# A change to a kernel

A Trainium2 kernel in raw Bass. Each change is traced through the code before it is run; then its result is given, and at the end why.

## The inputs

From the reference program:

~~~python
kernel_name = 'mk_xattn_ffn_d1_seqx_r4_da2e3f'
~~~

The reference program's inputs, by name, type and shape:

~~~text
x: float32 [4, 512, 256]
ctx_1024: float32 [4, 512, 256]
L0_xattn_Wq: float32 [256, 256]
L0_xattn_bq: float32 [256]
L0_xattn_Wk: float32 [256, 256]
L0_xattn_bk: float32 [256]
L0_xattn_Wv: float32 [256, 256]
L0_xattn_bv: float32 [256]
L0_xattn_Wg: float32 [256, 256]
L0_xattn_bg: float32 [256]
L0_xattn_Wo: float32 [256, 256]
L0_xattn_bo: float32 [256]
L0_ffn_gate_w: float32 [256, 8]
L0_ffn_base_wgu: float32 [256, 1408]
L0_ffn_base_wd: float32 [704, 256]
L0_ffn_exp_wgu: float32 [8, 256, 1408]
L0_ffn_exp_wd: float32 [8, 704, 256]
~~~

## The kernel

This version passes the check below. Parts that the changes do not touch are left out, as marked.

~~~python
from contextlib import ExitStack
import concourse.bass as bass
from concourse import mybir
F32 = mybir.dt.float32
F32R = mybir.dt.float32r
I32 = mybir.dt.int32
ALU = mybir.AluOpType
ACT = mybir.ActivationFunctionType
X = mybir.AxisListType.X
ds = bass.ds
P = 128
BATCH, NTOK, D = 4, 512, 256
T = BATCH * NTOK
KD = D // P
HEADS, HDIM = 16, 16
GH = HEADS // 2
SEG = 256
NSEG = T // SEG
UNITS = NSEG + BATCH
PAIRS = GH // 2
LN_EPS = 1e-5
F = 704
FB = 6
FSZ = [P] * (F // P) + [F % P]
E = 8
TOPK = 2
JOBS = T * TOPK // SEG + E - 1
COLS = 2 * (JOBS + 1)
ROWS = T + SEG
BIG = 3.0e38
def build(nc, x, ctx_in, Wq, bq, Wk, bk, Wv, bv, Wg, bg, Wo, bo, gate_w, base_wgu, base_wd,
# ... lines 32 to 35 left out
    out_seg = out[0:T, :].rearrange("(s p a) d -> s p (a d)", p=P, a=2)
    xn_seg = xn_tab[0:T, :].rearrange("(s p a) d -> s p (a d)", p=P, a=2)
    es = ExitStack()
    with es:
        def sb(name, shape, dt=F32, where=None):
            return (where or es).enter_context(nc.sbuf_tensor(name, shape, dt))
        def ps(name, shape=(P, 512), where=None):
            return (where or es).enter_context(nc.psum_tensor(name, list(shape), F32))
        starts = []
        def sem(name, start=0):
            made = es.enter_context(nc.semaphore(name))
            starts.append((made, start))
            return made
        def at(waited, count):
            return count + next(n for made, n in starts if made is waited)
        x_all = sb("x_all", [P, NSEG, 2 * D])
        ident = sb("ident", [P, P])
        headmask = sb("headmask", [P, GH])
# ... lines 54 to 59 stand in the diff
        wg_s = sb("wg_s", [P, KD, D])
        wo_s = sb("wo_s", [P, KD, D])
        gw_s = sb("gw_s", [P, KD, E])
        bias_s = sb("bias_s", [P, 3, 2])
# ... lines 64 to 66 left out
        gT = sb("gT", [P, UNITS * SEG])
        attn = sb("attn", [P, UNITS * SEG])
# ... lines 69 to 71 left out
        veps = [sb(f"veps{h}", [P, 2]) for h in range(2)]
        rstd = [sb(f"rstd{h}", [P, 2]) for h in range(2)]
        raw_gu0 = sb("raw_gu0", [P, KD, 2 * F])
        raw_d0 = sb("raw_d0", [P, FB, D])
        logits = sb("logits", [P, 2 * NSEG, E])
# ... lines 77 to 80 left out
        qT = sb("qT", [P, UNITS * SEG], where=early)
        kT = sb("kT", [P, UNITS * SEG], where=early)
        v_all = sb("v_all", [P, UNITS * 2, P], where=early)
        km = [sb(f"km{r}", [P, 2, SEG], where=early) for r in range(PAIRS)]
        qs = [sb(f"qs{h}", [P, SEG], where=early) for h in range(2)]
        vpad = [sb(f"vpad{h}", [P, 2, GH, P], where=early) for h in range(2)]
# ... lines 87 to 89 left out
        rsum = [sb(f"rsum{h}", [P, 2, GH], where=early) for h in range(2)]
        rinv = [sb(f"rinv{h}", [P, 2, GH], where=early) for h in range(2)]
        rexp = [sb(f"rexp{h}", [P, 2, GH, HDIM], where=early) for h in range(2)]
# ... lines 93 to 96 left out
        shared = ExitStack()
        x2h = sb("x2h", [P, NSEG, KD, SEG], F32R, where=shared)
        x2l = sb("x2l", [P, NSEG, KD, SEG], F32R, where=shared)
        shared.close()
# ... lines 101 to 117 left out
        NT = 2 * NSEG
        desc = sb("desc", [P, E])
        k256 = sb("k256", [P, T // SEG])
        jcol = sb("jcol", [1, JOBS + 1])
        rowid = sb("rowid", [P, TOPK, NT])
        spare = sb("spare", [P, JOBS + 1, 2])
        iota = sb("iota", [P, P])
        m1 = sb("m1", [P, TOPK, NT])
        eq = sb("eq", [P, NT, E])
        fi = sb("fi", [P, NT])
        sel = sb("sel", [P, TOPK, NT, E])
        l2 = sb("l2", [P, NT, E])
        wexp = sb("wexp", [P, 3, NT])
        wts = sb("wts", [P, TOPK, NT])
        member = sb("member", [P, NT, E])
        scan = [sb(f"scan{r}", [P, NT, E]) for r in range(2)]
        ntile = sb("ntile", [P, E, T // SEG])
        tiles = sb("tiles", [P, E])
        tend = [sb(f"tend{r}", [P, E]) for r in range(2)]
        pos = sb("pos", [P, NT, E])
        poss = sb("poss", [P, TOPK, NT])
        posi = sb("posi", [P, 3, TOPK, NT], I32)
        posf = sb("posf", [P, 2, TOPK, NT])
        jobe = sb("jobe", [1, JOBS + 1, E])
        jobf = sb("jobf", [1, JOBS + 1])
        jobi = sb("jobi", [1, JOBS + 1], I32)
# ... lines 144 to 149 left out
        zero = sb("zero", [P, 2, D])
        bank = [ps(f"bank{n}") for n in range(8)]
        ld_w = sem("ld_w")
# ... lines 153 to 156 left out
        consts = sem("consts")
        dv = sem("dv")
        gp = sem("gp")
        var_rdy = sem("var_rdy")
        rstd_rdy = sem("rstd_rdy")
        xn_rdy = sem("xn_rdy")
        xt_ps = sem("xt_ps", 2)
        ct_ps = sem("ct_ps", 2)
        xt_ev = sem("xt_ev", 1)
# ... lines 166 to 171 stand in the diff
        s_ps = sem("s_ps", 9)
        m_rdy = sem("m_rdy")
        p_rdy = sem("p_rdy", 4)
        t_ps = sem("t_ps", 3)
# ... lines 176 to 178 left out
        rt_ps = sem("rt_ps", 2)
# ... lines 180 to 184 left out
        x1_rdy = sem("x1_rdy", 2)
# ... lines 186 to 190 left out
        x2h_rdy, x2l_rdy = sem("x2h_rdy", 2), sem("x2l_rdy", 2)
        ld_gu = [sem(f"ld_gu{h}") for h in range(2)]
        ld_d = [sem(f"ld_d{h}") for h in range(2)]
        wh_rdy, wl_rdy = sem("wh_rdy"), sem("wl_rdy")
# ... lines 195 to 213 left out
        def alone(eng):
            eng.sem_inc(passed, 1)
        def view(t, *shape):
            pat = {2: "p (a b) -> p a b", 3: "p (a b c) -> p a b c"}[len(shape)]
            n = 1
            for k in shape:
                n *= k
# ... lines 221 to 226 stand in the diff
        @block.sync
        def _(sp):
            def load_ctx(s, h):
                sp.dma_start(ctx_s[h][:, :], ctx_seg[s]).then_inc(ld_c[h], 16)
# ... lines 231 to 236 stand in the diff
                    sp.sem_inc(made, start)
            with sp.Fori(1, NSEG // 2) as i:
                for h in range(2):
                    sp.wait_ge(ld_c[h], 16 * i)
                    alone(sp)
                    sp.wait_ge(ct_ps, at(ct_ps, 2 * i + (h - 1)))
                    load_ctx(2 * i + h, h)
            def load_gu(h, w):
                sp.dma_start(raw_gu[h][:, :, :], w.rearrange("(k p) f -> p k f", p=P)).then_inc(ld_gu[h], 16)
# ... lines 246 to 251 left out
            with sp.Fori(0, NSEG // 2) as i:
                for h in range(2):
                    sp.wait_ge(xn2_rdy, 2 * i + (h + 1))
                    alone(sp)
                    sp.wait_ge(xn2_st[h], at(xn2_st[h], 16 * i))
                    sp.dma_start(xn_seg[2 * i + h], xn[h][:, :, :].rearrange("p a d -> p (a d)")).then_inc(xn2_st[h], 16)
            sp.wait_ge(consts, 2)
            sp.dma_start(xn_tab[T:ROWS, :].rearrange("(a p) d -> p a d", a=2), zero[:, :, :]).then_inc(zero_st, 16)
            sp.dma_start(out[T:ROWS, :].rearrange("(a p) d -> p a d", a=2), zero[:, :, :]).then_inc(zero_st, 16)
            def expert_of(j):
                return ds(sp.value_load(jobi[0:1, ds(j, 1)], min_val=0, max_val=E - 1), 1)
            def expert_gu(j, h):
                sp.wait_ge(wl_rdy, FB * j)
                alone(sp)
                load_gu(h, exp_wgu[expert_of(j), :, :].rearrange("u k f -> (u k) f"))
            def expert_d(j, h):
                sp.wait_ge(wdl_rdy, FB * j)
                alone(sp)
                load_d(h, exp_wd[expert_of(j), :, :].rearrange("u k n -> (u k) n"))
            def store(s, h, n):
                sp.wait_ge(y_rdy, at(y_rdy, s + 1))
                alone(sp)
# ... lines 274 to 278 left out
            sp.wait_ge(wl_rdy, FB)
# ... lines 280 to 282 left out
            with sp.Fori(1, NSEG // 2 - 1) as i:
# ... lines 284 to 291 left out
            with sp.Fori(1, JOBS // 2) as i:
# ... lines 293 to 296 left out
            expert_d(JOBS - 1, 0)
            for h, n in enumerate((JOBS // 2 + 1, JOBS // 2)):
                sp.wait_ge(ld_gu[h], raw_loads(h, n))
# ... lines 300 to 303 left out
            for a in range(2):
                sp.wait_ge(scat[a], at(scat[a], 16 * JOBS))
            sp.wait_ge(zero_st, 32)
        @block.gpsimd
        def _(pool):
            n = [0]
            def step(ins):
                n[0] += 1
                ins.then_inc(gp, 1)
                pool.wait_ge(gp, n[0])
            step(pool.memset(ident[:, :], 0.0))
            step(pool.affine_select(out=ident[:, :], in_=ident[:, :], compare_op=ALU.not_equal, fill=1.0,
                                    base=0, pattern=[[-1, P]], channel_multiplier=1))
            step(pool.memset(headmask[:, :], 1.0))
            step(pool.affine_select(out=headmask[:, :], in_=headmask[:, :], compare_op=ALU.is_ge, fill=0.0,
                                    base=0, pattern=[[-HDIM, GH]], channel_multiplier=1))
# ... lines 320 to 325 stand in the diff
                                    base=0, pattern=[[1, P]], channel_multiplier=-1))
# ... lines 327 to 373 stand in the diff
            def token_low2(s, h):
                pool.wait_ge(x2h_rdy, at(x2h_rdy, s + 1))
                alone(pool)
# ... lines 377 to 397 stand in the diff
                pool.wait_ge(xn2_st[h], at(xn2_st[h], 16 * (NSEG // 2)))
            def gather(j, h):
                pool.wait_ge(tj_ps, at(tj_ps, j))
                alone(pool)
                pool.tensor_copy(slot_g[:, :], toki[:, ds(2 * j, 2)]).then_inc(sg_cp, 1)
                pool.wait_ge(sg_cp, j + 1)
                alone(pool)
                for a in range(2):
                    pool.indirect_dma_start(xg[h][:, a, :], None, xn_tab[:, :],
                                            bass.IndirectOffsetOnAxis(slot_g[:, a:a + 1], 0)).then_inc(gath[h][a], 16)
            def scatter(j, h, first=False):
                if not first:
                    for a in range(2):
                        pool.wait_ge(scat[a], 16 * j)
                    alone(pool)
                pool.tensor_copy(slot_s[:, :], toki[:, ds(2 * j, 2)]).then_inc(ss_cp, 1)
                pool.wait_ge(ss_cp, at(ss_cp, j + 1))
                pool.wait_ge(y_rdy, at(y_rdy, j + (NSEG + 1)))
                alone(pool)
                for a in range(2):
                    pool.indirect_dma_start(out[:, :], bass.IndirectOffsetOnAxis(slot_s[:, a:a + 1], 0),
                                            y_s[h][:, a, :], None, compute_op=ALU.add).then_inc(scat[a], 16)
            def expert_job(j, h, n, last=False, previous="job"):
                if not last:
# ... lines 422 to 425 left out
                if previous:
                    scatter(j - 1, 1 - h, first=previous == "first")
                if not last:
# ... lines 429 to 431 left out
            expert_job(0, 0, 1, previous=None)
            for h in range(2):
                pool.wait_ge(out_st[h], at(out_st[h], 16 * (NSEG // 2)))
            expert_job(1, 1, 1, previous="first")
            expert_job(2, 0, 2)
            with pool.Fori(1, JOBS // 2 - 1) as i:
                expert_job(2 * i + 1, 1, i + 1)
                expert_job(2 * i + 2, 0, i + 2)
            expert_job(JOBS - 2, 1, JOBS // 2)
            expert_job(JOBS - 1, 0, JOBS // 2 + 1, last=True)
            scatter(JOBS - 1, 0)
        @block.scalar
        def _(sc):
            loads = [(w_s[:, :, :], w.rearrange("(k p) o -> p k o", p=P)) for w_s, w in
                     ((wq_s, Wq), (wk_s, Wk), (wg_s, Wg), (wv_s, Wv), (wo_s, Wo), (gw_s, gate_w))]
            for n, b in enumerate((bq, bk, bg)):
                for ob in range(2):
                    loads.append((bias_s[:, n, ob:ob + 1], b[ob * P:(ob + 1) * P].rearrange("(p u) -> p u", u=1)))
# ... lines 450 to 456 stand in the diff
            def input_tile(s, h):
                sc.wait_ge(xt_ps, at(xt_ps, s + 1))
                sc.wait_ge(v_ps, at(v_ps, s - 1))
                sc.activation(xT[h][:, :, :], view(bank[0], KD, SEG), ACT.Copy).then_inc(xt_ev, 1)
            def projected(s):
                g0, g1 = ds(SEG * s, SEG), ds(T + P * s, P)
                sc.wait_ge(q_ps, s + 1)
                sc.activation(qT[:, g0], bank[2][:, 0:SEG], ACT.Identity, bias=bias_m[:, 0, 0:1], scale=0.25)
                sc.activation(qT[:, g1], bank[2][:, SEG:SEG + P], ACT.Identity, bias=bias_m[:, 0, 1:2],
                              scale=0.25).then_inc(q_ev, 1)
                sc.wait_ge(g_ps1, s + 1)
                sc.activation(gT[:, g0], bank[4][:, 0:SEG], ACT.Exp, bias=bias_m[:, 1, 0:1], scale=-1.0)
                sc.activation(gT[:, g1], bank[4][:, SEG:SEG + P], ACT.Exp, bias=bias_m[:, 1, 1:2],
                              scale=-1.0).then_inc(ge_ev, 1)
            input_tile(0, 0)
            with sc.Fori(0, NSEG // 2 - 1) as i:
# ... lines 473 to 478 left out
            def exps(g, h, hp):
                r = g % 2 if isinstance(g, int) else hp % 2
                sc.wait_ge(t_ps, at(t_ps, 2 * g - 2))
                for qb in range(2):
                    sc.wait_ge(m_rdy, 2 * g + (qb + 1))
                    for k in range(2):
                        last = sc.activation(prob[r][:, qb, k, :], view(bank[2 * r + qb], 2, SEG)[:, k, :],
                                             ACT.Exp, bias=nmax[r][:, qb, k:k + 1],
                                             accum_out=rsum[h][:, qb, 2 * hp + k:2 * hp + k + 1])
                    last.then_inc(p_rdy, 1)
            def evacuate(g, hp):
                r = hp % 2
# ... lines 491 to 493 left out
            def attend(i, last_units=False):
                for c in range(2 * PAIRS):
# ... lines 496 to 500 left out
                    if c % PAIRS == PAIRS - 1:
                        h = c // PAIRS
                        sc.wait_ge(rt_ps, at(rt_ps, 2 * i + (h + 1)))
# ... lines 504 to 514 left out
            def attention_tile(s, h):
                sc.wait_ge(xo_ps, at(xo_ps, s - 1))
                sc.activation(ag[h][:, 0:SEG], attn[:, ds(SEG * s, SEG)], ACT.Copy)
                sc.activation(ag[h][:, SEG:SEG + P], attn[:, ds(P * s + T, P)], ACT.Copy).then_inc(ag_rdy, 1)
            def tokens2(s, h):
# ... lines 520 to 523 left out
                sc.activation(x2h[:, ds(s, 1), :, :].rearrange("p u k t -> p (u k) t"),
                              view(bank[2 + h], KD, SEG), ACT.Copy).then_inc(x2h_rdy, 1)
            sc.wait_ge(gated, UNITS)
# ... lines 527 to 553 left out
            def weigh(j, h):
                sc.wait_ge(dn_ps, at(dn_ps, FB * j + FB * (NSEG + 1)))
                sc.wait_ge(ss_cp, at(ss_cp, j))
                for a in range(2):
                    ins = sc.activation(y_s[h][:, a, :], view(bank[4 + h], 2, D)[:, a, :], ACT.Copy,
                                        scale=tokf[:, 1, ds(2 * j + a, 1)])
                ins.then_inc(y_rdy, 1)
            def mlp(m, j=None, h=None, n=None, n_next=1, own=True, following=True, previous=True):
                for fb in range(FB):
                    silu(m, fb)
                    if fb:
                        act_high(m, fb - 1)
                    if j is None:
                        continue
                    if fb < 3 and own:
                        split_down(j, h, fb + 3)
                    if fb == 2 and previous:
                        weigh(j - 1, 1 - h)
                    if fb >= 3 and following:
                        if fb == 3:
                            sc.wait_ge(ld_d[1 - h], raw_loads(1 - h, n_next, 32))
                        split_down(j + 1, 1 - h, fb - 3)
                        if fb == 4:
                            token_high(j + 1, 1 - h)
                act_high(m, FB - 1)
            for s in range(2):
                mlp(s)
# ... lines 581 to 583 left out
            with sc.Fori(2, NSEG - 1) as s:
                mlp(s)
            mlp(NSEG - 1, -1, 1, own=False, previous=False)
            mlp(NSEG, 0, 0, n_next=1, previous=False)
            for h in range(2):
                sc.wait_ge(out_st[h], at(out_st[h], 16 * (NSEG // 2)))
            with sc.Fori(0, JOBS // 2 - 1) as i:
                mlp(2 * i + (NSEG + 1), 2 * i + 1, 1, n_next=i + 2)
                mlp(2 * i + (NSEG + 2), 2 * i + 2, 0, n_next=i + 2)
            mlp(NSEG + JOBS - 2, JOBS - 2, 1, n_next=JOBS // 2 + 1)
            mlp(NSEG + JOBS - 1, JOBS - 1, 0, following=False)
            weigh(JOBS - 1, 0)
# ... lines 596 to 602 stand in the diff
                        last = pe.transpose(dst[:, kd * SEG + a * P:kd * SEG + (a + 1) * P],
                                            src[:, a, kd * P:(kd + 1) * P], ident[:, :])
                return last
            def input_tiles(s, h, n):
# ... lines 607 to 612 left out
            def project(s, bk, w, src, done, free):
                pe.wait_ge(free, at(free, s))
                for n, (c0, t0) in enumerate(((0, 0), (SEG, P))):
                    for kd in range(KD):
                        last = pe.matmul(bank[bk][:, c0:c0 + SEG - t0], w[:, kd, n * P:(n + 1) * P],
                                         src[:, kd, t0:SEG], start=(kd == 0), stop=(kd == KD - 1))
                last.then_inc(done, 1)
            def projections(s, h):
                pe.wait_ge(xt_ev, at(xt_ev, s + 1))
                project(s, 2, wq_s, xT[h], q_ps, q_ev)
                project(s, 4, wg_s, xT[h], g_ps1, ge_ev)
                pe.wait_ge(ct_ev, at(ct_ev, s + 1))
                project(s, 3, wk_s, cT[h], k_ps, k_ev)
                pe.wait_ge(v_ev, at(v_ev, s))
                for a in range(2):
                    n = P if a == 0 else D
                    for kd in range(KD):
                        last = pe.matmul(bank[5][:, a * D:a * D + n], cT[h][:, kd, a * P:(a + 1) * P],
                                         wv_s[:, kd, 0:n], start=(kd == 0), stop=(kd == KD - 1))
                last.then_inc(v_ps, 1)
            input_tiles(0, 0, 1)
            with pe.Fori(0, NSEG // 2 - 1) as i:
# ... lines 635 to 640 left out
            def scores(g, u, h, hp):
                if hp == 0:
                    pe.wait_ge(qs_rdy, u + 1)
                pe.wait_ge(km_rdy, g + 1)
                for qb in range(2):
                    pe.wait_ge(p_rdy, at(p_rdy, 2 * g + (qb - 3)))
                    pe.matmul(bank[2 * (hp % 2) + qb][:, :], qs[h][:, qb * P:(qb + 1) * P],
                              km[hp][:, :, :].rearrange("p k t -> p (k t)"), start=True, stop=True).then_inc(s_ps, 1)
            def transpose_probs(g, hp):
                pe.wait_ge(p_rdy, at(p_rdy, 2 * g + 2))
                for k in range(2):
                    pe.wait_ge(pt_ev[k], at(pt_ev[k], g))
                    for kb in range(2):
                        for qb in range(2):
                            last = pe.transpose(bank[4 + k][:, kb * SEG + qb * P:kb * SEG + (qb + 1) * P],
                                                prob[hp % 2][:, qb, k, kb * P:(kb + 1) * P], ident[:, :])
                    last.then_inc(t_ps, 1)
            def values(g, u, h, hp):
                if hp == 0:
                    pe.wait_ge(vp_rdy, u + 1)
                    pe.wait_ge(o_ev, at(o_ev, u))
                for k in range(2):
                    pe.wait_ge(pt_ev[k], at(pt_ev[k], g + 1))
                    for kb in range(2):
                        last = pe.matmul(bank[6][:, 0:SEG], vpad[h][:, kb, 2 * hp + k, :], pT[hp % 2][k][:, kb, :],
                                         start=(hp == 0 and k == 0 and kb == 0),
                                         stop=(hp == PAIRS - 1 and k == 1 and kb == 1))
                last.then_inc(pv_ps, 1)
                if hp == PAIRS - 1:
                    pe.wait_ge(rexp_rdy, u + 1)
                    pe.wait_ge(rts_rdy, at(rts_rdy, u))
                    for qb in range(2):
                        last = pe.transpose(bank[7][:, qb * P:(qb + 1) * P],
                                            rexp[h][:, qb, :, :].rearrange("p g c -> p (g c)"), ident[:, :])
                    last.then_inc(rt_ps, 1)
            def attend(i, last_units=False):
                for c in range(2 * PAIRS):
                    g = 8 * i + c
                    if not (last_units and c + 2 >= 2 * PAIRS):
                        n = c + 2
                        scores(g + 2, 2 * i + n // PAIRS, (n // PAIRS) % 2, n % PAIRS)
# ... lines 682 to 687 stand in the diff
            with pe.Fori(0, UNITS // 2 - 1) as i:
                attend(i)
            attend(UNITS // 2 - 1, True)
            def out_project(s, h):
                pe.wait_ge(ag_rdy, s + 1)
                pe.wait_ge(x1_rdy, at(x1_rdy, s - 1))
                xo = view(bank[h], 2, D)
                even, odd, group1 = (ag[h][:, c * P:(c + 1) * P] for c in range(3))
                pe.matmul(xo[:, 0, :], even, wo_s[:, 0, :], start=True, stop=True)
# ... lines 697 to 707 stand in the diff
                    for kd in range(KD):
                        last = pe.matmul(bank[7][:, ds(2 * E * s + a * E, E)], x2T[h][:, kd, a * P:(a + 1) * P],
                                         gw_s[:, kd, :], start=(kd == 0), stop=(kd == KD - 1))
                last.then_inc(lg_ps, 1)
            for h in range(2):
                out_project(h, h)
            with pe.Fori(0, NSEG // 2 - 1) as i:
                for h in range(2):
                    router_logits(2 * i + h, h)
            for h in range(2):
                router_logits(NSEG - 2 + h, h, next_one=False)
            def up(m, fb, high, low):
                sz = FSZ[fb]
                for n, (t, free, done) in enumerate(((0, sg_rdy, g_ps), (1, a_rdy, u_ps))):
                    pe.wait_ge(free, at(free, FB * m + (fb - 1)))
                    alone(pe)
                    o = bank[2 * n + fb % 2][0:sz, 0:SEG]
                    f0 = t * F + fb * P
                    for kd in range(KD):
                        pe.matmul(o, wh_gu[:, kd, f0:f0 + sz], high(kd), start=(kd == 0), stop=False)
                        pe.matmul(o, wh_gu[:, kd, f0:f0 + sz], low(kd), start=False, stop=False)
                        last = pe.matmul(o, wl_gu[:, kd, f0:f0 + sz], high(kd), start=False, stop=(kd == KD - 1))
                    last.then_inc(done, 1)
            def down(m, fb, h):
# ... lines 732 to 737 left out
                for a in range(2):
# ... lines 739 to 743 left out
                    last = pe.matmul(y[:, a, :], act_l[0:sz, fb, t], wh_d[0:sz, fb, :], start=False,
                                     stop=(fb == FB - 1 and a == 1), skip_group_check=True)
                last.then_inc(dn_ps, 1)
            def mlp(m, h, high, low, previous=True, each=None, job=None):
                for fb in range(FB):
                    if job is not None:
                        pe.wait_ge(wl_rdy, FB * job + (FB + fb + 1))
                    up(m, fb, high, low)
                    if fb >= 2:
                        if job is not None:
                            pe.wait_ge(wdl_rdy, FB * job + (FB + fb - 1))
                        down(m, fb - 2, h)
                    elif previous:
                        if job is not None and previous != "shared":
                            pe.wait_ge(wdl_rdy, FB * job + (fb + 5))
# ... lines 759 to 769 stand in the diff
                    mem = member[:, :, :].rearrange("p t e -> p (t e)")
                    pe.matmul(bank[7][:, 0:P], tri[:, :], mem, start=True, stop=True)
                    pe.matmul(bank[7][:, P:2 * P], ones[:, :], mem, start=True, stop=True).then_inc(pre_ps, 1)
            slots = bank[7][:, 0:2 * COLS]
            def place_tokens(s):
                def each(fb):
# ... lines 776 to 779 left out
                return each
# ... lines 781 to 785 left out
            def expert_job(j, h, n_next=None, previous=True):
                def each(fb):
                    if fb == 3 and n_next is not None:
# ... lines 789 to 797 stand in the diff
                      skip_group_check=True).then_inc(hot_ps, 1)
            with pe.Fori(1, 3) as i:
                for h in range(2):
                    shared(2 * i + h, h, each=place_tokens(2 * i + h))
            shared(NSEG - 2, 0)
            shared(NSEG - 1, 1, each=lambda fb: job_tokens(0, 0, 1) if fb == 3 else None)
            expert_job(0, 0, 1, previous="shared")
            with pe.Fori(0, JOBS // 2 - 1) as i:
                expert_job(2 * i + 1, 1, i + 2)
                expert_job(2 * i + 2, 0, i + 2)
            expert_job(JOBS - 2, 1, JOBS // 2 + 1)
            expert_job(JOBS - 1, 0)
            for fb in (FB - 2, FB - 1):
                pe.wait_ge(wdl_rdy, FB * JOBS + (fb + 1))
                down(NSEG + JOBS - 1, fb, 0)
        @block.vector
        def _(ve):
# ... lines 815 to 820 left out
            def step(ins):
                mark(ins)
                chained()
            def loop_of(i, per):
                chain.update(i=i, per=per, at=chain["n"])
            def loop_end(count):
                assert chain["n"] - chain["at"] == chain["per"], (chain, "per")
                chain["n"] += chain["per"] * (count - 1)
                chain.update(i=0, per=0)
            def variance(src, h, done):
                alone(ve)
# ... lines 832 to 834 left out
                alone(ve)
# ... lines 836 to 838 left out
                ve.tensor_scalar(veps[h][:, :], mv[h][:, :, 1], LN_EPS, None, ALU.add).then_inc(done, 1)
            def normalise(src, h, done):
                for a in range(2):
                    last = ve.tensor_scalar(xn[h][:, a, :], src[:, a, :], mv[h][:, a, 0:1], rstd[h][:, a:a + 1],
                                            ALU.subtract, ALU.mult)
                last.then_inc(done, 1)
            def seg_rows(s):
                return x_all[:, ds(s, 1), :].rearrange("p u (a d) -> p (u a) d", a=2)
# ... lines 847 to 850 left out
            def norm(s, h):
                ve.wait_ge(rstd_rdy, s + 1)
                ve.wait_ge(xt_ps, at(xt_ps, s - 1))
                normalise(seg_rows(s), h, xn_rdy)
            def keys(s):
                ve.wait_ge(k_ps, s + 1)
# ... lines 857 to 871 stand in the diff
                ve.tensor_tensor(v_all[:, ds(2 * s, 2), :], pv[:, :, 0:P],
                                 bv_b[:, 0:P].unsqueeze(1).to_broadcast([P, 2, P]), ALU.add)
                ve.tensor_tensor(v_all[:, ds(2 * NSEG + s, 1), :].rearrange("p u f -> p (u f)"), pv[:, 1, P:D],
                                 bv_b[:, P:D], ALU.add).then_inc(v_ev, 1)
            def project_steps(s, h, ahead=2):
                if ahead >= 1:
# ... lines 878 to 887 stand in the diff
                variance(seg_rows(h), h, var_rdy)
            for h in range(2):
                norm(h, h)
            context_tile(0, 0)
            ve.wait_ge(ld_x2, 16)
            with ve.Fori(0, NSEG // 2 - 1) as i:
# ... lines 894 to 899 left out
            def maxima(g, hp):
                for qb in range(2):
                    ve.wait_ge(s_ps, at(s_ps, 2 * g + (qb + 1)))
                    ve.tensor_reduce(nmax[hp % 2][:, qb, :], view(bank[2 * (hp % 2) + qb], 2, SEG), X, ALU.max,
                                     negate=True).then_inc(m_rdy, 1)
            def evacuate(g, hp):
                ve.wait_ge(t_ps, at(t_ps, 2 * g + 1))
                ve.wait_ge(pv_ps, at(pv_ps, g - 1))
                ve.tensor_copy(pT[hp % 2][0][:, :, :], view(bank[4], 2, SEG)).then_inc(pt_ev[0], 1)
            def attend(i, last_units=False):
                for c in range(2 * PAIRS):
                    g = 8 * i + c
                    h = c // PAIRS
                    u = 2 * i + h
                    if not (last_units and c + 2 >= 2 * PAIRS):
                        maxima(g + 2, (c + 2) % PAIRS)
                    if not (last_units and c + 1 >= 2 * PAIRS):
                        evacuate(g + 1, (c + 1) % PAIRS)
                    if c % PAIRS == PAIRS - 2:
                        ve.wait_ge(p_rdy, at(p_rdy, 2 * g + 4))
                        step(ve.reciprocal(rinv[h][:, :, :], rsum[h][:, :, :]))
                        ve.tensor_copy(rexp[h][:, :, :, :], rinv[h][:, :, :].unsqueeze(3).to_broadcast([P, 2, GH, HDIM]))\
                            .then_inc(rexp_rdy, 1)
                    if c % PAIRS == PAIRS - 1:
                        ve.wait_ge(rts_rdy, at(rts_rdy, u + 1))
                        ve.tensor_tensor(attn[:, ds(SEG * u, SEG)], bank[6][:, 0:SEG], rts[h][:, :],
                                         ALU.mult).then_inc(o_ev, 1)
# ... lines 927 to 932 stand in the diff
            with ve.Fori(0, UNITS // 2 - 1) as i:
                loop_of(i, 2)
                attend(i)
            loop_end(UNITS // 2 - 1)
            attend(UNITS // 2 - 1, True)
            def high_up(m, r, fb):
                ve.tensor_copy(gu(wh_gu, fb), gu(raw_gu[r], fb)).then_inc(wh_rdy, 1)
            def low_up(m, r, fb):
# ... lines 941 to 951 stand in the diff
                ve.tensor_tensor(seg_rows(s), seg_rows(s), view(bank[h], 2, D), ALU.add).then_inc(x1_rdy, 1)
                ve.wait_ge(x1_rdy, at(x1_rdy, s + 1))
                variance(seg_rows(s), h, var2)
# ... lines 955 to 961 left out
            with ve.Fori(0, NSEG // 2 - 1) as i:
                loop_of(i, 8)
                for h in range(2):
                    residual1(2 * i + (h + 1), 1 - h)
                    norm2(2 * i + h, h, i)
            loop_end(NSEG // 2 - 1)
# ... lines 968 to 973 stand in the diff
            def top(c, src):
                step(ve.tensor_reduce(m1[:, c, :], src, X, ALU.max))
                step(ve.tensor_tensor(eq[:, :, :], src, over_e(m1[:, c, :]), ALU.is_equal))
                step(ve.tensor_tensor(eq[:, :, :], eq[:, :, :], by_e, ALU.mult))
                step(ve.tensor_reduce(fi[:, :], eq[:, :, :], X, ALU.max))
                step(ve.tensor_tensor(sel[:, c, :, :], by_e, over_e(fi[:, :]), ALU.is_equal))
            def route_top():
                ve.wait_ge(lg_ps, at(lg_ps, NSEG))
                step(ve.tensor_copy(logits[:, :, :], view(bank[7], 2 * NSEG, E)))
                ve.wait_ge(consts, 2)
                top(0, logits[:, :, :])
            def route_second():
                step(ve.scalar_tensor_tensor(out=l2[:, :, :], in0=sel[:, 0, :, :], scalar=-BIG, in1=logits[:, :, :],
                                             op0=ALU.mult, op1=ALU.add))
                top(1, l2[:, :, :])
                ve.tensor_tensor(wexp[:, 0, :], m1[:, 1, :], m1[:, 0, :], ALU.subtract).then_inc(dif_rdy, 1)
                ve.tensor_tensor(member[:, :, :], sel[:, 0, :, :], sel[:, 1, :, :], ALU.add).then_inc(m_in, 1)
            def route_weights():
                ve.wait_ge(ex_rdy, 1)
                step(ve.tensor_scalar(wexp[:, 2, :], wexp[:, 1, :], 1.0, None, ALU.add))
                step(ve.reciprocal(wts[:, 0, :], wexp[:, 2, :]))
                step(ve.tensor_tensor(wts[:, 1, :], wts[:, 0, :], wexp[:, 1, :], ALU.mult))
            def route_counts():
                ve.wait_ge(pre_ps, 1)
                step(ve.tensor_copy(scan[0][:, :, :], view(bank[7], 2, NT, E)[:, 1, :, :]))
                step(ve.tensor_copy(pos[:, :, :], view(bank[7], 2, NT, E)[:, 0, :, :]))
                step(ve.tensor_tensor(pos[:, :, :], pos[:, :, :], scan[0][:, :, :], ALU.subtract))
                r, d = 0, 1
                while d < NT:
                    step(ve.tensor_copy(scan[1 - r][:, 0:d, :], scan[r][:, 0:d, :]))
                    step(ve.tensor_tensor(scan[1 - r][:, d:NT, :], scan[r][:, d:NT, :], scan[r][:, 0:NT - d, :], ALU.add))
                    r, d = 1 - r, 2 * d
                step(ve.tensor_tensor(pos[:, :, :], pos[:, :, :], scan[r][:, :, :], ALU.add))
            def route_jobs():
                step(ve.tensor_tensor(ntile[:, :, :], scan[(NT.bit_length() - 1) % 2][:, NT - 1, :].unsqueeze(2).to_broadcast([P, E, T // SEG]),
                                      k256[:, :].unsqueeze(1).to_broadcast([P, E, T // SEG]), ALU.is_gt))
                step(ve.tensor_reduce(tiles[:, :], ntile[:, :, :], X, ALU.add))
                step(ve.tensor_copy(tend[0][:, :], tiles[:, :]))
                r, d = 0, 1
                while d < E:
# ... lines 1014 to 1021 left out
            def route_places():
# ... lines 1023 to 1035 left out
                ve.sem_inc(pre_ev, 1)
# ... lines 1037 to 1039 left out
            def one_hot(s, c):
# ... lines 1041 to 1045 left out
                ve.tensor_scalar(val[c % 4][:, 1, :], iota[:, 0:COLS], col_of[:, k], wt_of[:, k],
                                 ALU.is_equal, ALU.mult).then_inc(hot_rdy, 1)
            def gate(m, fb):
# ... lines 1049 to 1053 left out
                ve.tensor_tensor(act[fb % 2][0:sz, :], sg[fb % 2][0:sz, :], bank[2 + fb % 2][0:sz, 0:SEG],
                                 ALU.mult).then_inc(a_rdy, 1)
# ... lines 1056 to 1069 left out
            def residual(s, h, n):
                ve.wait_ge(dn_ps, at(dn_ps, FB * s + FB))
                ve.wait_ge(out_st[h], at(out_st[h], 16 * n - 16))
                ve.tensor_tensor(y_s[h][:, :, :], seg_rows(s), view(bank[4 + h], 2, D), ALU.add).then_inc(y_rdy, 1)
# ... lines 1074 to 1077 left out
            def mlp(m, each=lambda fb: None, job=None, h=None, n_next=None):
                for fb in range(FB):
                    gate(m, fb)
                    if fb:
                        act_low(m, fb - 1)
                    if n_next is not None:
                        if fb == 0:
                            ve.wait_ge(ld_gu[1 - h], raw_loads(1 - h, n_next))
                        high_up(job + 2, 1 - h, fb)
                        if fb:
                            low_up(job + 2, 1 - h, fb - 1)
                        if fb == 4:
                            token_low(job + 1, 1 - h)
                    each(fb)
                act_low(m, FB - 1)
                if n_next is not None:
                    low_up(job + 2, 1 - h, FB - 1)
            def hot_and_residual(s, h, n):
                def each(fb):
# ... lines 1097 to 1132 left out
~~~

## The check

Each version is built for the chip and then run in the instruction-level simulator with its race detector on. The run must end, and the outputs must be finite and agree with the reference within bounds. A version can fail by a data race, a semaphore race, a deadlock, NaN or inf, wrong values, a read of memory that it has not written, or a refusal by the build. The simulator fills memory that was never written with NaN and refuses most reads of bytes that still belong to an earlier tile.

## Change 1, to the kernel above

~~~diff
--- before.py
+++ after.py
@@ -54,6 +54,7 @@
         ones = sb("ones", [P, P])
         tri = sb("tri", [P, P])
         halves = sb("halves", [P, 2])
+        minus1 = sb("minus1", [P, 1])
         wq_s = sb("wq_s", [P, KD, D])
         wk_s = sb("wk_s", [P, KD, D])
         wv_s = sb("wv_s", [P, KD, D])
@@ -166,6 +167,7 @@
         ct_ev = sem("ct_ev", 1)
         q_ps, k_ps, g_ps1, v_ps = sem("q_ps"), sem("k_ps"), sem("g_ps1"), sem("v_ps", 2)
         q_ev, k_ev, ge_ev, v_ev = sem("q_ev", 1), sem("k_ev", 1), sem("ge_ev", 1), sem("v_ev", 1)
+        gate_sum = sem("gate_sum")
         gate_rdy = sem("gate_rdy")
         bm_rdy = sem("bm_rdy")
         qs_rdy, vp_rdy, km_rdy = sem("qs_rdy"), sem("vp_rdy"), sem("km_rdy")
@@ -221,6 +223,7 @@
             return t[:, 0:n].rearrange(pat, **dict(zip("abc", shape)))
         def gu(t, fb):
             return t[:, :, :].rearrange("p k (t f) -> p k t f", t=2)[:, :, :, fb * P:fb * P + FSZ[fb]]
+        WEIGHT_LOADS = 14
         HOT = 8
         def raw_loads(h, n, size=16):
             return size * n + (size if h == 0 else 0)
@@ -231,6 +234,7 @@
             for h in range(2):
                 sp.dma_start(x_all[:, h, :], x_seg[h]).then_inc(ld_x[h], 16)
                 load_ctx(h, h)
+            sp.wait_ge(ld_w, 16 * WEIGHT_LOADS)
             sp.dma_start(x_all[:, 2:NSEG, :], x_seg[2:NSEG].rearrange("s p d -> p s d")).then_inc(ld_x2, 16)
             for made, start in starts:
                 if start:
@@ -320,6 +324,7 @@
             step(pool.affine_select(out=headmask[:, :], in_=headmask[:, :], compare_op=ALU.is_ge, fill=0.0,
                                     base=HDIM - 1, pattern=[[HDIM, GH]], channel_multiplier=-1))
             step(pool.memset(halves[:, :], -0.5))
+            step(pool.memset(minus1[:, :], -1.0))
             step(pool.memset(ones[:, :], 1.0))
             step(pool.memset(tri[:, :], 1.0))
             step(pool.affine_select(out=tri[:, :], in_=tri[:, :], compare_op=ALU.is_gt, fill=0.0,
@@ -327,47 +332,62 @@
             for h in range(2):
                 step(pool.memset(vpad[h][:, :, :, :], 0.0))
             pool.sem_inc(consts, 1)
-            with pool.Fori(0, NSEG // 2) as i:
-                for h in range(2):
-                    pool.wait_ge(var_rdy, 2 * i + (h + 1))
-                    pool.tensor_tensor(rstd[h][:, :], veps[h][:, :], halves[:, :], ALU.pow).then_inc(rstd_rdy, 1)
+            def rsqrt1(s, h):
+                pool.wait_ge(var_rdy, s + 1)
+                pool.tensor_tensor(rstd[h][:, :], veps[h][:, :], halves[:, :], ALU.pow).then_inc(rstd_rdy, 1)
+            def gate_of(s):
+                pool.wait_ge(ge_ev, at(ge_ev, s + 1))
+                alone(pool)
+                g0, g1 = gT[:, ds(SEG * s, SEG)], gT[:, ds(T + P * s, P)]
+                pool.tensor_scalar(g0, g0, 1.0, None, ALU.add)
+                pool.tensor_scalar(g1, g1, 1.0, None, ALU.add).then_inc(gate_sum, 1)
+                pool.wait_ge(gate_sum, s + 1)
+                alone(pool)
+                pool.tensor_tensor(g0, g0, minus1[:, 0:1].to_broadcast([P, SEG]), ALU.pow)
+                pool.tensor_tensor(g1, g1, minus1[:, 0:1].to_broadcast([P, P]), ALU.pow).then_inc(gate_rdy, 1)
+            def operands(u, h):
+                cols = ds(SEG * u, SEG)
+                pool.wait_ge(s_ps, at(s_ps, 8 * u - 8))
+                alone(pool)
+                pool.tensor_copy(qs[h][:, :], qT[:, cols]).then_inc(qs_rdy, 1)
+                for hp in range(PAIRS):
+                    pool.wait_ge(s_ps, at(s_ps, 8 * u + (2 * hp - 6)))
+                    alone(pool)
+                    pool.tensor_tensor(km[hp][:, :, :],
+                                       kT[:, cols].unsqueeze(1).to_broadcast([P, 2, SEG]),
+                                       headmask[:, 2 * hp:2 * hp + 2].unsqueeze(2).to_broadcast([P, 2, SEG]),
+                                       ALU.mult).then_inc(km_rdy, 1)
+                pool.wait_ge(rt_ps, at(rt_ps, u - 1))
+                alone(pool)
+                for kb in range(2):
+                    diag = vpad[h][:, kb, :, :].rearrange("p g c -> p (g c)")
+                    last = pool.tensor_copy(
+                        bass.AP(diag.tensor, diag.offset, [list(diag.ap[0]), [P + HDIM, GH], [1, HDIM]]),
+                        v_all[:, ds(2 * u + kb, 1), :].rearrange("p u (g c) -> p (u g) c", g=GH))
+                last.then_inc(vp_rdy, 1)
+            for h in range(2):
+                rsqrt1(h, h)
+            with pool.Fori(0, NSEG // 2 - 1) as i:
+                for h in range(2):
+                    rsqrt1(2 * i + (h + 2), h)
+                    gate_of(2 * i + h)
+            pool.wait_ge(q_ev, at(q_ev, 1))
+            pool.wait_ge(k_ev, at(k_ev, 1))
+            pool.wait_ge(v_ev, at(v_ev, 1))
+            operands(0, 0)
+            for h in range(2):
+                gate_of(NSEG - 2 + h)
             pool.wait_ge(q_ev, at(q_ev, NSEG))
             pool.wait_ge(k_ev, at(k_ev, NSEG))
             pool.wait_ge(v_ev, at(v_ev, NSEG))
-            with pool.Fori(0, UNITS // 2) as i:
-                for h in range(2):
-                    u = 2 * i + h
-                    cols = ds(SEG * u, SEG)
-                    pool.wait_ge(s_ps, at(s_ps, 8 * u - 8))
-                    alone(pool)
-                    pool.tensor_copy(qs[h][:, :], qT[:, cols]).then_inc(qs_rdy, 1)
-                    for hp in range(PAIRS):
-                        pool.wait_ge(s_ps, at(s_ps, 8 * u + (2 * hp - 6)))
-                        alone(pool)
-                        pool.tensor_tensor(km[hp][:, :, :],
-                                           kT[:, cols].unsqueeze(1).to_broadcast([P, 2, SEG]),
-                                           headmask[:, 2 * hp:2 * hp + 2].unsqueeze(2).to_broadcast([P, 2, SEG]),
-                                           ALU.mult).then_inc(km_rdy, 1)
-                    pool.wait_ge(rt_ps, at(rt_ps, u - 1))
-                    alone(pool)
-                    for kb in range(2):
-                        diag = vpad[h][:, kb, :, :].rearrange("p g c -> p (g c)")
-                        last = pool.tensor_copy(
-                            bass.AP(diag.tensor, diag.offset, [list(diag.ap[0]), [P + HDIM, GH], [1, HDIM]]),
-                            v_all[:, ds(2 * u + kb, 1), :].rearrange("p u (g c) -> p (u g) c", g=GH))
-                    last.then_inc(vp_rdy, 1)
+            operands(1, 1)
+            with pool.Fori(1, UNITS // 2) as i:
+                for h in range(2):
+                    operands(2 * i + h, h)
             pool.tensor_tensor(x_all[:, :, :].rearrange("p s (a d) -> p (s a) d", a=2),
                                x_all[:, :, :].rearrange("p s (a d) -> p (s a) d", a=2),
                                bo_b[:, :].unsqueeze(1).to_broadcast([P, 2 * NSEG, D]), ALU.add).then_inc(xbo_rdy, 1)
             pool.wait_ge(o_ev, at(o_ev, UNITS))
-            step(pool.memset(zero[:, :, :], 0.0))
-            step(pool.iota(desc[:, :], [[-1, E]], base=E, channel_multiplier=0, allow_small_or_imprecise_dtypes=True))
-            step(pool.iota(k256[:, :], [[SEG, T // SEG]], base=0, channel_multiplier=0, allow_small_or_imprecise_dtypes=True))
-            step(pool.iota(jcol[:, :], [[1, JOBS + 1]], base=0, channel_multiplier=0, allow_small_or_imprecise_dtypes=True))
-            step(pool.iota(rowid[:, :, :].rearrange("p c (s a) -> p c s a", a=2), [[0, TOPK], [SEG, NSEG], [1, 2]], base=1, channel_multiplier=2, allow_small_or_imprecise_dtypes=True))
-            step(pool.iota(spare[:, :, :], [[0, JOBS + 1], [P, 2]], base=T + 1, channel_multiplier=1, allow_small_or_imprecise_dtypes=True))
-            step(pool.iota(iota[:, :], [[1, P]], base=0, channel_multiplier=0, allow_small_or_imprecise_dtypes=True))
-            pool.sem_inc(consts, 1)
             def rsqrt2(s, h):
                 pool.wait_ge(var2, s + 1)
                 pool.tensor_tensor(rstd[h][:, :], veps[h][:, :], halves[:, :], ALU.pow).then_inc(rstd2, 1)
@@ -377,21 +397,29 @@
                 pool.tensor_tensor(x2l[:, ds(s, 1), :, :].rearrange("p u k t -> p (u k) t"), x2T[h][:, :, :],
                                    x2h[:, ds(s, 1), :, :].rearrange("p u k t -> p (u k) t").bitcast(F32),
                                    ALU.subtract).then_inc(x2l_rdy, 1)
-            for h in range(2):
-                rsqrt2(h, h)
-            with pool.Fori(0, NSEG // 2 - 1) as i:
-                for h in range(2):
-                    token_low2(2 * i + h, h)
-                    rsqrt2(2 * i + (h + 2), h)
-            for h in range(2):
-                token_low2(NSEG - 2 + h, h)
             def low_down(m, r, blocks=range(FB)):
                 for fb in blocks:
                     sz = FSZ[fb]
                     pool.wait_ge(wd_rdy, FB * m + (fb + 1))
                     pool.tensor_tensor(wl_d[0:sz, fb, :], raw_d[r][0:sz, fb, :],
                                        wh_d[0:sz, fb, :].bitcast(F32), ALU.subtract).then_inc(wdl_rdy, 1)
+            for h in range(2):
+                rsqrt2(h, h)
             low_down(0, 0)
+            with pool.Fori(0, NSEG // 2 - 1) as i:
+                for h in range(2):
+                    token_low2(2 * i + h, h)
+                    rsqrt2(2 * i + (h + 2), h)
+            for h in range(2):
+                token_low2(NSEG - 2 + h, h)
+            step(pool.memset(zero[:, :, :], 0.0))
+            step(pool.iota(desc[:, :], [[-1, E]], base=E, channel_multiplier=0, allow_small_or_imprecise_dtypes=True))
+            step(pool.iota(k256[:, :], [[SEG, T // SEG]], base=0, channel_multiplier=0, allow_small_or_imprecise_dtypes=True))
+            step(pool.iota(jcol[:, :], [[1, JOBS + 1]], base=0, channel_multiplier=0, allow_small_or_imprecise_dtypes=True))
+            step(pool.iota(rowid[:, :, :].rearrange("p c (s a) -> p c s a", a=2), [[0, TOPK], [SEG, NSEG], [1, 2]], base=1, channel_multiplier=2, allow_small_or_imprecise_dtypes=True))
+            step(pool.iota(spare[:, :, :], [[0, JOBS + 1], [P, 2]], base=T + 1, channel_multiplier=1, allow_small_or_imprecise_dtypes=True))
+            step(pool.iota(iota[:, :], [[1, P]], base=0, channel_multiplier=0, allow_small_or_imprecise_dtypes=True))
+            pool.sem_inc(consts, 1)
             pool.wait_ge(slots_rdy, 1)
             pool.wait_ge(zero_st, 32)
             for h in range(2):
@@ -450,7 +478,8 @@
             loads += [(bv_b[:, :], bv.partition_broadcast(P)), (bo_b[:, :], bo.partition_broadcast(P))]
             for dst, src in loads:
                 sc.dma_start(dst, src).then_inc(ld_w, 16)
-            sc.wait_ge(ld_w, 16 * len(loads))
+            assert len(loads) == WEIGHT_LOADS
+            sc.wait_ge(ld_w, 16 * WEIGHT_LOADS)
             sc.activation(bias_m[:, 0, :], bias_s[:, 0, :], ACT.Copy, scale=0.25)
             sc.activation(bias_m[:, 1, :], bias_s[:, 2, :], ACT.Copy, scale=-1.0).then_inc(bm_rdy, 1)
             sc.wait_ge(bm_rdy, 1)
@@ -596,7 +625,7 @@
         @block.tensor
         def _(pe):
             pe.wait_ge(consts, 1)
-            pe.wait_ge(ld_w, 16 * 14)
+            pe.wait_ge(ld_w, 16 * WEIGHT_LOADS)
             def transposes(dst, src):
                 for kd in range(KD):
                     for a in range(2):
@@ -682,6 +711,8 @@
                     if not (last_units and c + 1 >= 2 * PAIRS):
                         transpose_probs(g + 1, (c + 1) % PAIRS)
                     values(g, 2 * i + c // PAIRS, c // PAIRS, c % PAIRS)
+            for evacuated in (q_ev, k_ev, v_ev, ge_ev):
+                pe.wait_ge(evacuated, at(evacuated, NSEG))
             scores(0, 0, 0, 0)
             scores(1, 0, 0, 1)
             transpose_probs(0, 0)
@@ -697,11 +728,11 @@
                 pe.matmul(xo[:, 1, :], odd, wo_s[:, 0, :], start=True, stop=False)
                 pe.matmul(xo[:, 1, :], group1, wo_s[:, 1, :], start=False, stop=True).then_inc(xo_ps, 1)
             def router_logits(s, h, next_one=True):
+                if next_one:
+                    out_project(s + 2, h)
                 pe.wait_ge(xn2_rdy, s + 1)
                 pe.wait_ge(x2h_rdy, at(x2h_rdy, s - 1))
                 transposes(bank[2 + h], xn[h]).then_inc(t2_ps, 1)
-                if next_one:
-                    out_project(s + 2, h)
                 pe.wait_ge(t2_ev, s + 1)
                 alone(pe)
                 for a in range(2):
@@ -759,11 +790,11 @@
                         down(m - 1, fb + FB - 2, 1 - h)
                     if each:
                         each(fb)
-            def shared(s, h, previous=True, each=None):
+            def shared(s, h, previous=True, each=None, job=None):
                 def tokens(t):
                     return lambda kd: t[:, ds(s, 1), kd, :].rearrange("p u t -> p (u t)")
                 pe.wait_ge(x2l_rdy, at(x2l_rdy, s + 1))
-                mlp(s, h, tokens(x2h), tokens(x2l), previous, each)
+                mlp(s, h, tokens(x2h), tokens(x2l), previous, each, job)
             def count_tokens(fb):
                 if fb == 0:
                     pe.wait_ge(m_in, 1)
@@ -789,9 +820,8 @@
                         job_tokens(j + 1, 1 - h, n_next)
                 pe.wait_ge(xjl_rdy, at(xjl_rdy, j + 1))
                 mlp(j + NSEG, h, lambda kd: xjh[h][:, kd, :], lambda kd: xjl[h][:, kd, :], previous, each, j)
-            pe.wait_ge(wl_rdy, FB)
+            shared(0, 0, previous=False, job=-1)
             pe.wait_ge(wdl_rdy, FB)
-            shared(0, 0, previous=False)
             shared(1, 1, each=count_tokens)
             pe.wait_ge(pre_ev, 1)
             pe.matmul(slots, ones[:, :], val[0][:, :, :].rearrange("p v c -> p (v c)"), start=True, stop=False,
@@ -857,15 +887,6 @@
                 ve.tensor_scalar(kT[:, ds(SEG * s, SEG)], bank[3][:, 0:SEG], bias_s[:, 1, 0:1], None, ALU.add)
                 ve.tensor_scalar(kT[:, ds(T + P * s, P)], bank[3][:, SEG:SEG + P], bias_s[:, 1, 1:2], None,
                                  ALU.add).then_inc(k_ev, 1)
-            def gate_of(s):
-                g0, g1 = ds(SEG * s, SEG), ds(T + P * s, P)
-                ve.wait_ge(ge_ev, at(ge_ev, s + 1))
-                ve.tensor_scalar(gT[:, g0], gT[:, g0], 1.0, None, ALU.add)
-                ve.tensor_scalar(gT[:, g1], gT[:, g1], 1.0, None, ALU.add).then_inc(gate_rdy, 1)
-                ve.wait_ge(gate_rdy, s + 1)
-                alone(ve)
-                ve.reciprocal(gT[:, g0], gT[:, g0])
-                ve.reciprocal(gT[:, g1], gT[:, g1])
             def values_of(s):
                 ve.wait_ge(v_ps, at(v_ps, s + 1))
                 pv = view(bank[5], 2, D)
@@ -878,10 +899,9 @@
                     context_tile(s + 1, 1 - h)
                 if ahead >= 2:
                     variance(seg_rows(s + 2), h, var_rdy)
-                gate_of(s)
+                keys(s)
                 if ahead >= 2:
                     norm(s + 2, h)
-                keys(s)
                 values_of(s)
             for h in range(2):
                 ve.wait_ge(ld_x[h], 16)
@@ -927,6 +947,7 @@
                         ve.wait_ge(o_ev, at(o_ev, u + 1))
                         ve.tensor_tensor(attn[:, ds(SEG * u, SEG)], attn[:, ds(SEG * u, SEG)], gT[:, ds(SEG * u, SEG)],
                                          ALU.mult).then_inc(gated, 1)
+            ve.wait_ge(gate_rdy, NSEG)
             maxima(0, 0)
             maxima(1, 1)
             evacuate(0, 0)
@@ -941,11 +962,6 @@
                 ve.wait_ge(wh_rdy, FB * m + (fb + 1))
                 ve.tensor_tensor(gu(wl_gu, fb), gu(raw_gu[r], fb), gu(wh_gu, fb).bitcast(F32),
                                  ALU.subtract).then_inc(wl_rdy, 1)
-            ve.wait_ge(ld_gu[0], 16)
-            for fb in range(FB):
-                high_up(0, 0, fb)
-            for fb in range(FB):
-                low_up(0, 0, fb)
             ve.wait_ge(o_ev, at(o_ev, UNITS))
             def residual1(s, h):
                 ve.wait_ge(xo_ps, at(xo_ps, s + 1))
@@ -968,6 +984,12 @@
             residual1(NSEG - 1, 1)
             norm2(NSEG - 2, 0, NSEG // 2 - 1)
             norm2(NSEG - 1, 1, NSEG // 2 - 1)
+            ve.wait_ge(ld_gu[0], 16)
+            for fb in range(FB):
+                high_up(0, 0, fb)
+                if fb:
+                    low_up(0, 0, fb - 1)
+            low_up(0, 0, FB - 1)
             by_e = desc[:, :].unsqueeze(1).to_broadcast([P, NT, E])
             def over_e(t):
                 return t.unsqueeze(2).to_broadcast([P, NT, E])
~~~

### Trace

1. Hunks in order:
   - `minus1` [P,1] is allocated, the semaphore `gate_sum` and the constant `WEIGHT_LOADS = 14` are added.
   - Sync waits on `ld_w` before loading `x_all[:, 2:NSEG]`.
   - Pool memsets `minus1` and takes over `gate_of` (`gT`, `ge_ev`, `gate_sum`, `gate_rdy`). It interleaves this with `rsqrt1`, and builds unit 0's `qs`, `km`, `vpad` early.
   - Pool runs `low_down(0, 0)` before `token_low2`, and writes `zero` and the iotas after it.
   - Scalar uses the constant.
   - Tensor waits for `q_ev, k_ev, v_ev, ge_ev` before `scores(0…)`, runs `out_project(s + 2)` before the transposes of `s`, and passes `job=-1` to the first shared MLP.
   - Vector loses `gate_of`, runs `keys` before `norm`, waits on `gate_rdy`, and splits weight 0 after `norm2`.

2. Does the sync wait stall startup? Scalar's list has 6 weights, 3 × 2 biases and 2 broadcasts: 14. Its DMAs are issued with no printed wait in front, so `ld_w` reaches 224. The starting values in `starts` are added after this wait, so others merely begin later. Nothing that feeds `ld_w` needs them. Vector still waits `ld_x2 >= 16` before segment 2.

3. Are the new Pool operands legal and written? `minus1` is written by a `step`, which waits on `gp`, before any `gate_of`. `gT` and `minus1` are SBUF, so the rule that GpSimd has no PSUM port, which the Trainium skill states in "PSUM — Partial Sum Buffer", is kept. `pow` with a tensor exponent is already how `rstd` is made here. The value is (1 + exp)^-1 with a base above 1, so it is finite and equals the old reciprocal.

4. Is the in-place add then pow ordered? The adds on `g0` and `g1` are followed by `wait_ge(gate_sum, s + 1)`, with the increment on the `g1` add. Each Q7 core serves its own 16 partitions and takes its instructions in turn ("GPSIMD Engine Reference" in the Trainium skill), so completion of the second add on all cores implies the first. For s=0 the wait is 1, for s=7 it is 8, for s=15 it is 16, one increment each. `g0` is s·256 to s·256+255, `g1` is T+128s onward; scalar writes both before `ge_ev`, whose start of 1 makes the wait s+2. Scalar writes other columns meanwhile.

5. Who reads the gate? Vector multiplies by `gT[:, ds(SEG * u, SEG)]` in the attention loop. `ve.wait_ge(gate_rdy, NSEG)` stands before `maxima(0, 0)`. Sixteen increments come: 14 from the loop, 2 after `operands(0, 0)`. All units, the 4 group-1 ones included, are covered.

6. Can Pool and Vector lock each other in the first phase? Vector at step s does `variance(s+2)`, `keys(s)`, `norm(s+2)`, the last waiting for `rstd_rdy` s+3. Pool reaches `rsqrt1(s+2)` after `gate_of(s-1)`. For s=0 nothing lies between. For s=5 it needs `ge_ev` of segment 4, whose gate projection on the tensor queue precedes `k_ps` of 4, already waited in `keys(4)`; scalar's exponentials wait for `q_ps`, `g_ps1`. For s=13, `variance(15)` gives `var_rdy` 16, and Pool's last loop trip takes it. `keys(s)` waits for `k_ps` s+1, needing segment s projected: its `xn` came two steps earlier, and `context_tile(s+1)` stands ahead. The tensor loop's own body is left out, but one segment of lookahead, as `input_tiles(0, 0, 1)` suggests, needs only `norm(s+1)`, which is done. No cycle shows.

7. Are `veps` and `rstd` overwritten early? `variance(s+2)` rewrites `veps[h]` after `norm(s)` waited for `rstd_rdy` s+1, so Pool has read it. `rstd[h]` is rewritten only after `var_rdy` s+3, which Vector signals after `normalise(s)` in its FIFO. Covered.

8. Does the early `operands(0, 0)` read finished data? It waits `q_ev`, `k_ev`, `v_ev` at one, that is 2 each. Unit 0 reads `qT`/`kT` columns 0–255 and `v_all` 0–1, written by segment 0. The `s_ps` waits are 1, then 3, 5, 7, 9 against a start of 9, and `rt_ps` waits 1 against 2: all met. Unit 1 comes after full counts; its `km[0]` waits for 9+2, both matmuls of `scores(0)`. The loop covers units 2 to 19, so each unit is built once.

9. Formerly `qs_rdy` implied that every projection bank was drained. Now `scores(0)` would hit banks 0, 1, and `transpose_probs` banks 4, 5. The added loop waits all four evacuation counts at NSEG, covering banks 2, 3, 4 and 5. Banks 0 and 1 were drained before `xt_ev` and `ct_ev` of segment 15, waited in `projections`. Ranging over bank × quadrant, no engine is left reading there.

10. Is `x_all += bo_b` still behind its phase-1 readers? Pool waits `k_ev` at NSEG before `operands(1, 1)`; `norm(15)` precedes `keys(14)`'s successors and `keys(15)` in Vector order. Covered.

11. Tensor reorder: `out_project(s+2)` waits `ag_rdy` s+3 and `x1_rdy` s+1 before the transposes of s. For s=0, `residual1(0)` frees bank 0 and waits for `xo_ps` 1. Scalar's `attention_tile(2)` waits `xo_ps` 1. If scalar ran `tokens2(0)` before `attention_tile(2)`, it would wait for transposes now queued behind `out_project(2)`: a cycle. The scalar loop's order is in the left-out lines. Vector is fine: `residual1(s+1)` then `norm2(s)`, with `out_project(s+1)` already issued.

12. Pool's `low_down(0, 0)` now waits `wd_rdy` 1..6 between `rsqrt2(1)` and `token_low2(0)`. If scalar split the down weight only after all `tokens2`, `rsqrt2(2)` would never come. That split also lies in left-out lines. The printed lines show no cycle in either place.

13. `consts` reaches 2 later. Sync waits it after its `xn2_rdy` loop ends, Vector in `route_top` after `lg_ps`; Pool needs neither of them in between. `gp` counts follow the new program order, since `step` numbers at trace time. `zero` still waits behind `o_ev`.

14. `shared(0, 0, previous=False, job=-1)`: `wl_rdy` waits are -6+6+fb+1 = 1 to 6, and `wdl_rdy` waits at fb=2..5 are 1 to 4 for blocks 0..3. Blocks 4, 5 run in `shared(1)` after `wdl_rdy` 6. Each `low_up(fb)` waits `wh_rdy` fb+1, so both halves are ready. Sync's `wl_rdy` wait of 6 stands after its `xn2` stores, so the later Vector split holds nothing that it feeds. The moved split contains no `step`, so `loop_of(i, 8)` holds.

15. Weighing: every visible hand-off closes. The riskiest new access is Vector's read of Pool-written `gT`, closed by `ve.wait_ge(gate_rdy, NSEG)`. The remaining danger is a hang through the unseen scalar order in steps 11 and 12. The forecast is a pass, with deadlock as the alternative.

Verdict before the run: it passes the check (chance of passing: 73 in 100).

### Result

The version failed with a data race.

~~~text
PsumBankConflict: PSUM bank conflict (core 0): PE WRITE(bank3) and the earlier Activation READ(bank3) both use PSUM bank 3, partitions 0-31, and nothing orders them: the earlier instruction is Activation instruction #346 and engine PE is only synchronized with Activation instructions through #345.
Prior Instruction I-1641 : ACT Activation out=[dt.float32r@x2h_set+3584:[[4096, 128], [1, 512]]] in=[dt.float32@bank3_set:[[512, 128], [1, 512]], 0, 1, 0] func=ActivationFunctionType.Copy  update:S[x2h_rdy]++1
Current Instruction I-3007 :  PE Matmult out=[dt.float32@bank3_set:[[512, 128], [1, 256]]] in=[dt.float32r@x2h_set:[[4096, 128], [1, 256]], dt.float32r@wh_gu_set+832:[[2816, 128], [1, 128]]] start_tensor_calc=True stop_tensor_calc=False tile_size=(128, 128) tile_position=(0, 0) 
~~~

## Trying a fix

PE's matmul into `bank3` reads `wh_gu_set+832`, which is F + P: the second half at fb=1, on segment 0, so `shared(0, 0)`. Scalar's read writes `x2h_set+3584`, 7 × 512: segment 7, the last, since NSEG is 8. `tokens2` copies `bank[2 + h]` there and raises `x2h_rdy`. Formerly `wdl_rdy` at FB stood before `shared(0, 0)`, and `low_down(0, 0)` followed `token_low2(7)`, which waits for that copy. The change moved `low_down` ahead of `token_low2` and that wait behind `shared(0, 0)`. The remaining `x2l_rdy` wait covers segment 0 only; `router_logits(7)` waits for `x2h_rdy` through segment 5. PE must wait for the full `x2h_rdy` count before `shared(0, 0)`; this keeps both moves. Banks 0 and 1 are already covered by `xn2_rdy`.

~~~diff
--- before.py
+++ after.py
@@ -821,4 +821,5 @@
                 pe.wait_ge(xjl_rdy, at(xjl_rdy, j + 1))
                 mlp(j + NSEG, h, lambda kd: xjh[h][:, kd, :], lambda kd: xjl[h][:, kd, :], previous, each, j)
+            pe.wait_ge(x2h_rdy, at(x2h_rdy, NSEG))
             shared(0, 0, previous=False, job=-1)
             pe.wait_ge(wdl_rdy, FB)
~~~

The wait is for 8 + 2 = 10, exactly the starting count plus eight copies, so PE enters `bank2` and `bank3` after scalar's last read of either. Every transpose feeding those copies is already issued on PE, and Pool's `token_low2` needs the same copies, so no new cycle shows. No space is added. The remaining danger is another ordering that the old `wdl_rdy` wait carried, or one in left-out lines, hidden behind this stop. Chance of passing: 80 in 100.

The patched version passed the check.

The pass confirms that the full `x2h_rdy` wait restores the missing order, without a hang or a second fault in the simulator; the patched version was not run on a chip. The patch cures the fault and keeps both moves. The wait stands earlier than it must: only the matmuls of block 1 into bank 3 need the full count, and block 0 of `shared(0, 0)`, which does not touch bank 3, now waits too. "Banks 0 and 1 are already covered by `xn2_rdy`" rests partly on left-out lines of `norm2`.

## Why change 1 failed

The missing order is real for a chip too: the Trainium skill's "PSUM — Partial Sum Buffer" says that an overlapping TensorE write and ScalarE read of one bank and quadrant raise `PSUM_COLLISION` and spoil the read. Whether they overlap there is not run. Before the change the protection was indirect, through Pool's weight split; either move alone breaks it at this matmul.

The trace in hindsight. Step 14 went wrong. It recounted `wl_rdy` and `wdl_rdy` for the weights they guard, and never asked which PSUM banks the moved `pe.wait_ge(wdl_rdy, FB)` had protected. Step 9 asked that question before attention, but it was not repeated at the entry to `shared(0, 0)`. Step 15 was false in turn: it said that every visible hand-off closes, and left a hang as the remaining danger. The printed code had the answer in the removed order of `token_low2(NSEG - 2 + h, h)` and then `low_down(0, 0)`.

NSEG was also miscounted as 16, in steps 4, 5, 6, 8, 9 and 10. It is 2048 / 256 = 8, so `gate_rdy` gets 6 + 2 increments, the last segment is 7, the `gate_sum` waits end at 8, `variance(7)` belongs to s = 5, and the unit loop covers 2 to 11. The orderings argued there survive these numbers. The hangs left open in steps 11 and 12 rest on lines that the patched version shares, and it did not hang in the simulator.

To carry over. When a wait is moved or its producer is reordered, list what the producer had itself waited for, and check that every access ordered only through that wait is still ordered. For PSUM, check each bank that the next phase writes against the last ScalarE or VectorE access to it.
